# A change to a kernel

A Trainium2 kernel in raw Bass. Each change is traced through the code before it is run; then its result is given, and at the end why.

## The inputs

The reference program's inputs, by name, type and shape:

~~~text
L0_attn_x: float32 [4, 512, 256]
L0_attn_Wq: float32 [256, 512]
L0_attn_Wk: float32 [256, 128]
L0_attn_Wv: float32 [256, 128]
L0_attn_Wo: float32 [512, 256]
L0_attn_lambda_q1: float32 [16]
L0_attn_lambda_k1: float32 [16]
L0_attn_lambda_q2: float32 [16]
L0_attn_lambda_k2: float32 [16]
L0_attn_gn_w: float32 [512]
L0_attn_gn_b: float32 [512]
L0_ffn_router_w: float32 [8, 256]
L0_ffn_w_gate_up: float32 [8, 256, 1024]
L0_ffn_w_down: float32 [8, 512, 256]
L0_ffn_shared_gate_up: float32 [256, 1024]
L0_ffn_shared_down: float32 [512, 256]
~~~

## The kernel

This version passes the check below. Parts that the changes do not touch are left out, as marked.

~~~python
from contextlib import ExitStack
import numpy as np
import concourse.bass as bass
from concourse import mybir
F32 = mybir.dt.float32
BF16 = mybir.dt.bfloat16
I32 = mybir.dt.int32
ALU = mybir.AluOpType
ACT = mybir.ActivationFunctionType
AX = mybir.AxisListType
P = 128
B, T, D = 4, 512, 256
H, KV, DH = 16, 4, 16
HS = 2 * H
DV = 2 * DH
QT = T // P
DC = D // P
SLOTS = 6
QPART = (0, 0, 0, 1, 1, 2)
KPART = (0, 1, 2, 0, 1, 0)
KROWS = SLOTS * DH
MROWS = KROWS + 2
LAMBDA_INIT = 0.2
EPS = 1e-5
NEG = -1e30
BEGUN = 1
NP = 4
E, F = 8, 512
NTOK = B * QT
NROUTE = NTOK + E - 1
LOOPED = (NROUTE - 2) // 2
WUP = DC * 2 * F
WEXP = WUP + F // P * D
class Chain:
    def __init__(self, eng, sem):
        self.eng, self.sem, self.n, self.turns = eng, sem, 0, 0
    def link(self, ins):
        self.n += 1
        ins.then_inc(self.sem, 1)
        self.eng.wait_ge(self.sem, self.turns + self.n)
    def turn(self, head, per, done):
        assert self.n in (head, head + per), (self.n, head, per)
        self.n, self.turns = head, done * per
STEPS = [(qt, g, kt) for qt in range(QT) for g in range(KV) for kt in range(qt + 1)]
NSTEP = len(STEPS)
NUNIT = QT * KV
DIAG = [n for n, (qt, g, kt) in enumerate(STEPS) if kt == qt]
def banks(qt):
    per = max(1, QT // (qt + 1))
    return [list(range(i, i + per)) for i in range(0, HS, per)]
NBANK = [len(banks(qt)) for qt in range(QT)]
FIRST_ST = [min(n for n, s in enumerate(STEPS) if s[0] == qt) for qt in range(QT)]
LAST_ST = [max(n for n, s in enumerate(STEPS) if s[0] == qt) for qt in range(QT)]
def spread(count, lo, hi):
    at = {}
    for i in range(count):
        at.setdefault(lo + i * (hi - lo) // count, []).append(i)
    return at
BANKS_AT = {}
# ... lines 60 to 62 left out
TASKS = {n: [] for n in range(NSTEP)}
# ... lines 64 to 70 left out
PER_TILE = ("affine", "turn", "project", "x2", "retake", "logits")
SHARED = [(name, fc) for fc in range(F // P) for name in ("shared_gate", "shared_up")] + [("shared_down", t) for t in range(QT)]
# ... lines 73 to 81 left out
HEAD = [("v", 0, 0), ("banks", (0, 0, 8), 0), ("mt", 0, 0), ("banks", (1, 0, 16), 0), ("mt", 1, 0)]
BOUNDARY = [("v", 0, 0), ("norm", NUNIT - 1, 1)]
TAIL = [(_name, _arg, 1 if _name.startswith("late") else 0) for _name, _arg in (
# ... lines 85 to 90 left out
MISC_TASKS = ("v", "mt", "norm", "mean", "var", "turn", "project", "tail_project", "retake", "logits",
              "shared_gate", "shared_up", "shared_down")
def tasks_at(n, ahead, post):
    return [t for t in TASKS[n] if t[2] == 0 or (t[2] < 0 and ahead) or (t[2] > 0 and post and (ahead or t[:2] not in SHARED))]
def body_tasks(ahead, post):
    return [t for n in range(NSTEP) for t in tasks_at(n, ahead, post)]
def misc_count(tasks):
    return sum(t[0] in MISC_TASKS for t in tasks)
FIRST, TURN = HEAD + body_tasks(True, False), BOUNDARY + body_tasks(True, True)
MISC_HEAD, MISC_TURN = misc_count(FIRST), misc_count(TURN)
BANK_HEAD, BANK_TURN = sum(NBANK) + NBANK[0] + NBANK[1], sum(NBANK)
ST_HEAD, ST_PREP = 4, 4
ST_TURN = ST_PREP + NSTEP
LINKS = {"norm": 2, "mean": 1, "project": 2, "gate": 2}
POOL_TURN = 2 + QT
DVE_TURN = sum(LINKS.get(t[0], 0) for t in TURN) + QT
def turned_maxima(b, qt, back):
    tasks, before = (FIRST, 0) if isinstance(b, int) and b == 0 else (TURN, MISC_HEAD + (b - 1) * MISC_TURN)
    return before + misc_count(tasks[:tasks.index(("mt", qt, back)) + 1])
PREP = [("cos", 0), ("sin", 0), ("even", 0), ("odd", 0), ("cos", 1), ("sin", 1), ("rest", 0), ("even", 1), ("odd", 1),
        ("cos", 2), ("low", 0), ("sin", 2), ("rest", 1), ("even", 2), ("odd", 2), ("low", 1), ("rest", 2), ("low", 2)]
PREP_AT = {k: i for i, k in enumerate(PREP)}
PREP_DONE = {k: i + 1 for i, k in enumerate(PREP)}
NPREP = len(PREP)
WRITES = 5
PREP_FROM = 6
def build(nc, x, wqk, wv, wo, lams, gnw, gnb, cos_d, sin_d, ident_d, mask_d,
          router, w_up, w_down, s_up, s_down, counts_d, tokens_d, spare_d, out):
    q_parts = nc.dram_tensor("q_parts", (B, 2, DH // 2, 2, 16, 3, QT, P), BF16, kind="Internal").ap()
    k_parts = nc.dram_tensor("k_parts", (B, 2, P, 3, QT, P), BF16, kind="Internal").ap()
    mrows = nc.dram_tensor("max_rows", (B, QT, 2 * HS, P), BF16, kind="Internal").ap()
    gated_rows = nc.dram_tensor("gated_rows", (B, T, D), F32, kind="Internal").ap()
    sorted_rows = nc.dram_tensor("sorted_rows", (NROUTE * P, D), F32, kind="Internal").ap()
    token_rows = nc.dram_tensor("token_rows", ((NTOK + NROUTE) * P, D), F32, kind="Internal").ap()
    slot_tokens = nc.dram_tensor("slot_tokens", (NROUTE * P, 1), I32, kind="Internal").ap()
    ctx = ExitStack()
    with ctx:
        def sb(name, shape, dt=F32):
            return ctx.enter_context(nc.sbuf_tensor(name, shape, dt))
        def sem(name):
            return ctx.enter_context(nc.semaphore(name))
        w_exp = sb("w_exp", [P, E * WEXP])
        work = sb("work", [P, 11264])
        class Place:
            def __init__(self, tensor):
                self.tensor, self.at = tensor, 0
            def take(self, columns, dt=F32):
                a = self.tensor[:, self.at:self.at + columns]
                self.at += columns
                return a if dt == F32 else a.bitcast(dt)
        early = Place(w_exp)
        raw = early.take(3 * 2 * T).rearrange("p (a h t) -> p a h t", a=3, h=2)
        parts = early.take(3 * 3 * T, BF16).rearrange("p (a h s q t) -> p a h s q t", a=3, h=2, s=3, q=QT)
        k_near = early.take(2 * KV * P, BF16).rearrange("p (r q t) -> p r q t", q=2, r=2 * KV)
        q_stack = early.take(QT * HS * P // 2, BF16).rearrange("p (q r t) -> p q r t", q=QT, r=HS)
        k_stack = early.take(QT * KV * P, BF16).rearrange("p (r q t) -> p r q t", q=QT, r=2 * KV)
        vo_lam = early.take(QT * KV * 2 * DV).rearrange("p (t g d) -> p t g d", t=QT, g=KV)
        probs = early.take(NP * 2 * T).rearrange("p (n s t) -> p n s t", n=NP, s=2)
        assert early.at <= E * WEXP and 2 * WEXP <= 3 * 2 * T + 3 * 3 * T
        assert 4 * WEXP <= 3 * 2 * T + 3 * 3 * T + 2 * KV * P + 2 * HS * P // 2
        mine = Place(work)
        att = mine.take(QT * H * DV).rearrange("p (q h d) -> p q h d", q=QT, h=H)
        dev = mine.take(QT * H * DV).rearrange("p (q h d) -> p q h d", q=QT, h=H)
        sq = mine.take(QT * H * DV).rearrange("p (q h d) -> p q h d", q=QT, h=H)
        rot = sq.rearrange("p q h d -> p (q h d)").rearrange("p (a h t) -> p a h t", a=2, h=2)
        gated_out = sq[:, 0:2].rearrange("p q h d -> p (q h d)").rearrange("p (n d) -> p n d", n=QT)
        shared_silu = sq[:, 2].rearrange("p h d -> p (h d)")
        tail_silus = sq[:, 2:4].rearrange("p q h d -> p q (h d)")
        shared_hidT = dev.rearrange("p q h d -> p (q h d)").rearrange("p (c t) -> p c t", c=F // P)
        vo = mine.take(QT * KV * 2 * DV).rearrange("p (t g d) -> p t g d", t=QT, g=KV)
        xin = mine.take(QT * D).rearrange("p (n d) -> p n d", n=QT)
# ... lines 162 to 186 left out
        hid = theirs.take(2 * F).rearrange("p (u f) -> p u f", u=2)
        hidT = theirs.take(2 * F).rearrange("p (u c t) -> p u c t", u=2, c=F // P)
        tail_zT = att.rearrange("p q h d -> p (q h d)").rearrange("p (q r t) -> p q r t", q=QT, r=4)
        late_hidT = tables[:, 0:QT * T].rearrange("p (c t) -> p c t", c=F // P)
        late_silus = ol
        wv_sb = sb("wv_sb", [P, DC, P])
        w_sh = sb("w_sh", [P, WEXP])
        router_sb = sb("router_sb", [P, DC, E])
        gw = sb("gw", [P, 2 * H * DH])
        gb = sb("gb", [P, 2 * H * DH])
        ident = sb("ident", [P, P])
        identb = sb("identb", [P, P], BF16)
        mask_f = sb("mask_f", [P, P])
        mask = sb("mask", [P, P], BF16)
        before = sb("before", [P, P], BF16)
        onesb = sb("onesb", [P, P], BF16)
        lamv = sb("lamv", [P, 4, DH])
        lamp = sb("lamp", [P, 2, DH])
        lams2 = sb("lams2", [P, 2])
        lame = sb("lame", [P, 2])
        neglam = sb("neglam", [P, 1])
        mneg = sb("mneg", [P, QT, HS])
        msplit = sb("msplit", [P, 2, P], BF16)
        mT = sb("mT", [2 * HS, 2, P], BF16)
        rl = sb("rl", [P, 4, 2])
        o12 = sb("o12", [P, 4, 2, DV])
        head_tot = sb("head_tot", [P, H])
        head_sq = sb("head_sq", [P, H])
        head_var = sb("head_var", [P, H])
        head_rstd = sb("head_rstd", [P, H])
        scale_row = sb("scale_row", [P, H, DV])
        averager = sb("averager", [P, P])
        st6 = sb("st6", [P, 6])
        mv = sb("mv", [P, 2, 2])
        rstd = sb("rstd", [P, 2])
# ... lines 222 to 248 left out
        s_ps = ctx.enter_context(nc.psum_tensor("s_ps", [P, 2, T], F32))
        st_ps = ctx.enter_context(nc.psum_tensor("st_ps", [P, 2, 2, T], F32))
        pv_ps = ctx.enter_context(nc.psum_tensor("pv_ps", [P, T], F32))
        misc = ctx.enter_context(nc.psum_tensor("misc", [P, T], F32))
        consts_loaded = sem("consts_loaded")
        ident_loaded = sem("ident_loaded")
        wqk_loaded = sem("wqk_loaded")
        consts_ready = sem("consts_ready")
# ... lines 257 to 270 left out
        bank_full = sem("bank_full")
        bank_done = sem("bank_done")
# ... lines 273 to 280 left out
        split_done = sem("split_done")
# ... lines 282 to 346 left out
        NCONST = 13
        def raw_q(pair):
            return raw[:, pair].rearrange("p h (q t) -> p h q t", q=QT)
        def prepare(eng, what, pair, rotated):
            X = raw[:, pair]
# ... lines 352 to 363 left out
        START_POOL = [(what, 0) for what in ("cos", "sin", "even", "odd", "rest", "low")]
        START_DVE = ([(what, pair) for pair in (1, 2) for what in ("cos", "sin", "even", "odd")]
                     + [(what, pair) for what in ("rest", "low") for pair in (1, 2)])
        START_CASTS = (1, 0, 2)
        def started(op):
            of, steps = (start_pool, START_POOL) if op[1] == 0 else (start_dve, START_DVE)
            return of, steps.index(op) + 1
# ... lines 371 to 383 left out
        def st_at(b, k, prep):
            return ST_HEAD + b * ST_TURN + (ST_PREP if prep else 0) + k + 1
        def prep_slot(b, k):
            return k + 1 if b is None else ST_HEAD + b * ST_TURN + k + 1
        class Misc:
            def __init__(self):
                self.n, self.turns = 0, 0
            def next(self):
                self.n += 1
                return self.turns + self.n
            def turn(self, head, per, done):
                assert self.n in (head, head + per), (self.n, head, per)
                self.n, self.turns = head, done * per
        def store_parts(engine, nb, pair, first=0, end=3, written=parts_written):
            if pair == 2:
                engine.dma_start(k_parts[nb, :, :, first:end].rearrange("h r s q t -> r h (s q t)"),
                                 parts[:, pair, :, first:end].rearrange("p h s q t -> p h (s q t)")).then_inc(written, 16)
            else:
                for h in range(2):
                    engine.dma_start(q_parts[nb, h, :, pair, :, first:end].rearrange("j r s q t -> j r (s q t)"),
                                     parts[:, pair, h, first:end].rearrange("p s q t -> p (s q t)")).then_inc(written, 16)
        @block.sync
        def _(sp):
            def load_x(b):
                sp.dma_start(xin[:], x[b].rearrange("(n p) d -> p n d", p=P)).then_inc(x_loaded, 16)
            sp.dma_start(ident[:], ident_d).then_inc(ident_loaded, 16)
            load_x(0)
            sp.dma_start(wqk_sb[:], wqk.rearrange("(c p) a h m -> p c a h m", p=P)).then_inc(wqk_loaded, 16)
            sp.dma_start(cos[:], cos_d).then_inc(consts_loaded, 16)
            sp.dma_start(sin[:], sin_d).then_inc(consts_loaded, 16)
            sp.dma_start(mask_f[:], mask_d).then_inc(consts_loaded, 16)
            sp.dma_start(wv_sb[:], wv.rearrange("(c p) m -> p c m", p=P)).then_inc(consts_loaded, 16)
            sp.dma_start(wo_sb[:], wo.rearrange("(c p) m -> p c m", p=P)).then_inc(consts_loaded, 16)
            for i, v in enumerate(lams):
                sp.dma_start(lamv[:, i, :], v.unsqueeze(0).to_broadcast([P, DH])).then_inc(consts_loaded, 16)
            sp.dma_start(gw[:], gnw.unsqueeze(0).to_broadcast([P, T])).then_inc(consts_loaded, 16)
            sp.dma_start(gb[:], gnb.unsqueeze(0).to_broadcast([P, T])).then_inc(consts_loaded, 16)
            sp.dma_start(router_sb[:], router.rearrange("(c p) e -> p c e", p=P)).then_inc(consts_loaded, 16)
            sp.dma_start(counts[:], counts_d.unsqueeze(0).to_broadcast([P, E + NTOK + NROUTE])).then_inc(consts_loaded, 16)
            sp.dma_start(w_sh[:, 0:WUP].rearrange("p (c n) -> p c n", c=DC), s_up.rearrange("(c p) n -> p c n", p=P)).then_inc(shared_loaded, 16)
            sp.dma_start(w_sh[:, WUP:WEXP].rearrange("p (c n) -> p c n", c=F // P), s_down.rearrange("(c p) n -> p c n", p=P)).then_inc(shared_loaded, 16)
            sp.dma_start(tokens[:], tokens_d).then_inc(tokens_ready, 16)
            sp.dma_start(slot_tokens, spare_d).then_inc(tokens_ready, 16)
            sp.wait_ge(zero_ready, 1)
            sp.dma_start(sorted_rows.rearrange("(n p) d -> p n d", p=P), zero_row.unsqueeze(1).to_broadcast([P, NROUTE, D])).then_inc(zeroed, 16)
            def await_parts(b, slots, part):
                if isinstance(b, int) and b == 0:
                    sp.wait_ge(start_written, WRITES * 16)
                    if all(part[s] == 0 for s in slots):
                        return
                sp.wait_ge(parts_written, (b + 1) * WRITES * 16)
            def load_q(b, qt, used, slots=range(SLOTS)):
                if used is not None:
                    sp.wait_ge(st_full, used)
                await_parts(b, slots, QPART)
                for s in slots:
                    sp.dma_start(q_stack[s * DH:(s + 1) * DH, qt],
                                 q_parts[b, :, :, :, :, QPART[s], qt].rearrange("h j a r t -> (h j) (a r) t")
                                 ).then_inc(q_loaded[qt], 16)
            def load_k(b):
                await_parts(b, range(SLOTS), KPART)
                for s in range(SLOTS):
                    sp.dma_start(k_stack[s * DH:(s + 1) * DH],
                                 k_parts[b, :, :, KPART[s]].rearrange("h (j r) q t -> (h j) r q t", j=8)[:, 0:2 * KV]
                                 ).then_inc(k_loaded, 16)
            def load_near(b, slots=range(SLOTS)):
                await_parts(b, slots, KPART)
                for s in slots:
                    sp.dma_start(k_near[s * DH:(s + 1) * DH],
                                 k_parts[b, :, :, KPART[s], 0:2].rearrange("h (j r) q t -> (h j) r q t", j=8)[:, 0:2 * KV]
                                 ).then_inc(near_loaded, 16)
            def max_rows(b, qt, fills):
                sp.wait_ge(misc_done, fills)
                sp.dma_start(mrows[b, qt], mT[:, qt % 2, :]).then_inc(max_stored, 16)
                sp.wait_ge(max_stored, (b * QT + qt + 1) * 16)
                sp.dma_start(q_stack[KROWS:MROWS, qt, :, :],
                             mrows[b, qt].rearrange("(m r) t -> m r t", m=2)).then_inc(max_loaded[qt], 16)
            def load_residual(b):
                sp.wait_ge(x2_done, BEGUN + b * QT)
                sp.dma_start(xres[:], x[b].rearrange("(n p) d -> p n d", p=P)).then_inc(xres_loaded, 16)
            def load_experts(first, end):
                for e in range(first, end):
                    w = w_exp[:, e * WEXP:(e + 1) * WEXP]
                    sp.dma_start(w[:, 0:WUP].rearrange("p (c n) -> p c n", c=DC), w_up[e].rearrange("(c p) n -> p c n", p=P)).then_inc(experts_loaded, 16)
                    sp.dma_start(w[:, WUP:WEXP].rearrange("p (c n) -> p c n", c=F // P), w_down[e].rearrange("(c p) n -> p c n", p=P)).then_inc(experts_loaded, 16)
            def store_gated(b):
                sp.wait_ge(gated_done, b + 1)
                sp.dma_start(gated_rows[b].rearrange("(n p) d -> p n d", p=P), gated_out[:]).then_inc(gated_stored, 16)
            def body(b, prep, post):
                if prep and post:
                    sp.wait_ge(st_full, prep_slot(b - 1, 0))
                    load_x(b + 1)
                if post:
                    sp.wait_ge(st_full, st_at(b - 1, NSTEP - 1, True))
                    load_k(b)
                    load_q(b, 3, None)
                if post:
                    load_residual(b - 1)
                max_rows(b, 2, turned_maxima(b, 2, 0))
                max_rows(b, 3, turned_maxima(b, 3, 0))
                if prep:
                    load_q(b + 1, 0, st_at(b, LAST_ST[0], prep))
                    sp.wait_ge(st_full, st_at(b, LAST_ST[1], prep))
                    load_near(b + 1)
                    load_q(b + 1, 1, None)
                    load_q(b + 1, 2, st_at(b, LAST_ST[2], prep))
                if not prep:
                    load_experts(0, 2)
                    sp.wait_ge(st_full, st_at(b, LAST_ST[1], prep))
                    load_experts(2, 4)
                if post:
                    store_gated(b - 1)
                if prep:
                    max_rows(b + 1, 0, turned_maxima(b, 0, -1))
                    max_rows(b + 1, 1, turned_maxima(b, 1, -1))
# ... lines 499 to 525 left out
            def load_tile(i, pair, r):
                if not (isinstance(pair, int) and pair == 0):
                    sp.wait_ge(turned, i - 1)
                sp.dma_start(xe[:, r], sorted_rows[bass.ds(i * P, P), :]).then_inc(tile_loaded[r], 16)
            def routed_turn(k, r):
                load_tile(2 * k + r, k, r)
# ... lines 532 to 536 left out
            sp.wait_ge(tokens_scattered, NTOK * 16)
            sp.dma_start(rows_of[:], slot_tokens.rearrange("(n p) o -> p (n o)", p=P), allow_slow_non_contiguous=True).then_inc(rows_of_loaded, 16)
            with sp.Fori(2, LOOPED) as k:
                for r in range(2):
# ... lines 541 to 552 left out
        def _(pe):
# ... lines 554 to 575 left out
                                                        start=(c == 0), stop=(c == DC - 1))
                    last.then_inc(st_full, 1)
            def score_bank(b, qt, i):
                v = bank.next()
                if not (isinstance(v, int) and v <= 2):
                    pe.wait_ge(bank_done, v - 2)
                rows = banks(qt)[i]
                w = (qt + 1) * P
                keys = k_near if qt < 2 else k_stack
                for n, hs in enumerate(rows):
                    gs = hs // 4
                    o = s_ps[:, (i % 2), n * w:(n + 1) * w]
                    nc.tensor.matmul(o, q_stack[0:KROWS, qt, hs, :], keys[0:KROWS, gs, 0:qt + 1, :], start=True, stop=False)
                    last = nc.tensor.matmul(o[:, w - P:w], identb[:], mask[:], start=False, stop=True)
                last.then_inc(bank_full, 1)
            def await_stacks(b, qt):
                pe.wait_ge(q_loaded[qt], (b + 1) * SLOTS * 16)
                if qt == 0:
                    pe.wait_ge(near_loaded, (b + 1) * SLOTS * 16)
                if qt == 2:
                    pe.wait_ge(k_loaded, (b + 1) * SLOTS * 16)
            def task(name, arg, b):
                if name == "banks":
                    qt, lo, hi = arg
                    await_stacks(b, qt)
                    for i in range(lo, hi):
# ... lines 602 to 636 left out
                elif name == "mt":
                    pe.wait_ge(split_done, b * QT + arg + 1)
                    last = nc.tensor.transpose(misc[:, 0:P // 2].bitcast(BF16), msplit[:, arg % 2, :], identb[:])
                elif name == "norm":
# ... lines 641 to 678 left out
            def scores(b, n, prep):
                qt, g, kt = STEPS[n]
                v = st_at(b, n, prep)
                if n == FIRST_ST[qt]:
                    pe.wait_ge(max_loaded[qt], (b + 1) * 16)
                pe.wait_ge(st_done, v - 2)
                for s in range(2):
                    gs = 2 * g + s
                    last = nc.tensor.matmul(st_ps[:, n % 2, s, :], (k_near if qt < 2 else k_stack)[0:MROWS, gs, kt, :],
                                            q_stack[0:MROWS, qt, gs * 4:gs * 4 + 4, :], start=True, stop=True)
                last.then_inc(st_full, 1)
# ... lines 690 to 703 left out
            def body(b, prep_next, post):
                if prep_next:
                    prep(b)
                scores(b, 0, prep_next)
                scores(b, 1, prep_next)
                for n in range(NSTEP):
                    if n + 2 < NSTEP:
                        scores(b, n + 2, prep_next)
                    now = [x for x in BANKS_AT.get(n, []) if x[2] == 0 or prep_next]
                    for part in (0, 1):
                        if part == 1 and n > 0:
                            weigh(b, n - 1, prep_next)
                        for qt, i, back in (now[:(len(now) + 1) // 2], now[(len(now) + 1) // 2:])[part]:
                            if i == 0:
                                await_stacks(b - back, qt)
                            score_bank(b - back, qt, i)
                    for name, arg, back in tasks_at(n, prep_next, post):
                        task(name, arg, b - back)
                weigh(b, NSTEP - 1, prep_next)
            def boundary(b):
                for name, arg, back in BOUNDARY:
                    task(name, arg, b - back)
            pe.wait_ge(ident_loaded, 16)
            prep(None)
            pe.wait_ge(consts_loaded, NCONST * 16)
            pe.wait_ge(consts_ready, 2)
            for name, arg, _ in HEAD:
                task(name, arg, 0)
# ... lines 732 to 745 left out
            nc.tensor.matmul(misc[:, 0:NTOK * E], before[:], chosenb[:], start=True, stop=True)
            nc.tensor.matmul(misc[:, NTOK * E:2 * NTOK * E], onesb[:], chosenb[:], start=True, stop=True).then_inc(ranked, 1)
            for fc in range(F // P):
                for half, done in ((0, tail_silu), (1, tail_hid)):
# ... lines 750 to 765 left out
            def turn_tile(pair, r):
                i = 2 * pair + r
                pe.wait_ge(tile_loaded[r], (pair + 1) * 16)
                if not (isinstance(i, int) and i == 0):
                    pe.wait_ge(turned_done, i)
                for ch in range(DC):
                    last = nc.tensor.transpose(s_ps[:, 0, ch * P:(ch + 1) * P], xe[:, r, ch * P:(ch + 1) * P], ident[:])
                last.then_inc(turned, 1)
            def up(pair, r, e):
                i = 2 * pair + r
                pe.wait_ge(turned_done, i + 1)
                if not (isinstance(i, int) and i < 2):
                    pe.wait_ge(hid_done, BEGUN + i - 1)
                for half in range(2):
                    for ch in range(DC):
                        w = w_exp[:, bass.ds(e * WEXP + ch * 2 * F + half * F, F)]
                        last = nc.tensor.matmul(st_ps[:, r, half, :], xeT[:, r, ch, :], w, start=(ch == 0), stop=(ch == DC - 1))
                last.then_inc(up_full, 1)
            def turn_hidden(pair, r):
                i = 2 * pair + r
                pe.wait_ge(hid_done, BEGUN + i + 1)
                if not (isinstance(i, int) and i == 0):
                    pe.wait_ge(hidT_done, BEGUN + i)
                for ch in range(F // P):
                    last = nc.tensor.transpose(s_ps[:, 1, ch * P:(ch + 1) * P], hid[:, r, ch * P:(ch + 1) * P], ident[:])
                last.then_inc(hid_turned, 1)
            def down(pair, r, e):
                i = 2 * pair + r
                pe.wait_ge(hidT_done, BEGUN + i + 1)
                if not (isinstance(i, int) and i < 1):
                    pe.wait_ge(down_done, BEGUN + i)
                for fc in range(F // P):
                    w = w_exp[:, bass.ds(e * WEXP + WUP + fc * D, D)]
                    last = nc.tensor.matmul(pv_ps[:, 0:D], hidT[:, r, fc, :], w, start=(fc == 0), stop=(fc == F // P - 1))
                last.then_inc(down_full, 1)
            def owner_of(i):
                return pe.value_load(owner[0:1, bass.ds(i, 1)], min_val=0, max_val=E - 1)
# ... lines 803 to 807 left out
            def routed_turn(k, r):
                i = 2 * k + r
                static = isinstance(i, int)
                turn_hidden(k, r)
                if not (static and i + 1 >= NROUTE):
                    up(k + r, 1 - r, owner_of(i + 1))
                if not (static and i + 2 >= NROUTE):
                    turn_tile(k + 1, r)
                down(k, r, owner_of(i))
# ... lines 817 to 822 left out
        def _(act):
            m = Misc()
            def evacuate(b, k):
                act.wait_ge(st_full, prep_slot(b, k))
                if k == 0:
                    nc.scalar.copy(xT[:], st_ps[:, 0]).then_inc(st_done, 1)
                else:
                    nc.scalar.copy(raw[:, k - 1], st_ps[:, k % 2]).then_inc(st_done, 1)
            def cast(nb, part, pair):
                if part == 0:
                    act.wait_ge(parts_written, nb * WRITES * 16)
                    act.wait_ge(prep_done, (nb - 1) * NPREP + PREP_DONE[("odd", pair)])
                    nc.scalar.copy(parts[:, pair, :, 0], raw_q(pair)).then_inc(high_done, 1)
                else:
                    act.wait_ge(prep_done, (nb - 1) * NPREP + PREP_DONE[("rest", pair)])
                    nc.scalar.copy(parts[:, pair, :, 1], raw_q(pair)).then_inc(mid_done, 1)
            def write_parts(nb, pair):
                act.wait_ge(prep_done, (nb - 1) * NPREP + PREP_DONE[("low", pair)])
                store_parts(act, nb, pair)
# ... lines 842 to 846 left out
            def task(name, arg, b):
# ... lines 848 to 860 left out
                if name == "top":
                    act.wait_ge(top_found, b + 1)
                    nc.scalar.activation(gate[:, 0], top_now[:], ACT.Exp, scale=-1.0).then_inc(gate_exp, 1)
                if name not in MISC_TASKS:
                    return
# ... lines 866 to 871 left out
                if name == "v":
# ... lines 873 to 876 left out
                    nc.scalar.copy(vo[:, :, :, 0:DV], values)
                    nc.scalar.activation(vo_lam[:, :, :, 0:DV], values, ACT.Copy, scale=neglam[:]).then_inc(misc_done, 1)
                elif name == "turn":
                    act.wait_ge(misc_full, v)
# ... lines 881 to 884 left out
            def body(b, prep, post):
                if prep:
                    for k in range(4):
                        evacuate(b, k)
                for n in range(NSTEP):
                    qt, g, kt = STEPS[n]
                    v = st_at(b, n, prep)
                    act.wait_ge(st_full, v)
                    if n >= NP or (isinstance(b, int) and b > 0):
                        act.wait_ge(pv_step, b * NSTEP + n + 1 - NP)
                    nc.scalar.activation(probs[:, n % NP], st_ps[:, n % 2], ACT.Exp, scale=float(DH) ** -0.5).then_inc(st_done, 1)
                    if n >= 2:
                        finish_unit(b, n - 2)
                    for name, arg, back in tasks_at(n - 1, prep, post) if n else []:
                        task(name, arg, b - back)
                    for what, part, pair in casts_at.get(n, []) if prep else []:
                        if what == "cast":
                            cast(b + 1, part, pair)
                        else:
                            write_parts(b + 1, pair)
                for name, arg, back in tasks_at(NSTEP - 1, prep, post):
                    task(name, arg, b - back)
                finish_unit(b, NSTEP - 1)
            def finish_unit(b, n):
                qt, g, kt = STEPS[n]
                if kt != qt:
                    return
                u = qt * KV + g
                act.wait_ge(pv_step, b * NSTEP + n + 1)
                nc.scalar.copy(ol[:, u % 2], pv_ps[:]).then_inc(pv_done, 1)
# ... lines 915 to 928 left out
            def boundary(b):
                for name, arg, back in BOUNDARY:
                    task(name, arg, b - back)
# ... lines 932 to 941 left out
            for fc in range(F // P):
                act.wait_ge(tail_full, 2 * fc + 1)
                if fc >= 2:
                    act.wait_ge(tail_hid, fc - 1)
                nc.scalar.activation(tail_silus[:, fc % 2], s_ps[:, 0], ACT.Silu).then_inc(tail_silu, 1)
            def take_tile(pair, r):
                act.wait_ge(turned, 2 * pair + r + 1)
                nc.scalar.copy(xeT[:, r], s_ps[:, 0, 0:D].rearrange("p (c t) -> p c t", c=DC)).then_inc(turned_done, 1)
            def make_silu(pair, r):
                act.wait_ge(up_full, 2 * pair + r + 1)
                nc.scalar.activation(silu[:, r], st_ps[:, r, 0, :], ACT.Silu).then_inc(silu_done, 1)
            def take_hidden(pair, r):
                act.wait_ge(hid_turned, 2 * pair + r + 1)
                nc.scalar.copy(hidT[:, r], s_ps[:, 1].rearrange("p (c t) -> p c t", c=F // P)).then_inc(hidT_done, 1)
            take_tile(0, 0)
            make_silu(0, 0)
            take_tile(0, 1)
            def routed_turn(k, r):
                i = 2 * k + r
                static = isinstance(i, int)
                take_hidden(k, r)
                if not (static and i + 1 >= NROUTE):
                    make_silu(k + r, 1 - r)
                if not (static and i + 2 >= NROUTE):
                    take_tile(k + 1, r)
# ... lines 967 to 977 left out
        def _(pool):
# ... lines 979 to 996 left out
            def task(name, arg, b):
# ... lines 998 to 1003 left out
                elif name == "affine":
                    z = dev[:, arg].rearrange("p h d -> p (h d)")
                    c.link(nc.gpsimd.tensor_tensor(z, z, scale_row[:].rearrange("p h d -> p (h d)"), ALU.mult))
                    nc.gpsimd.tensor_tensor(z, z, gb[:], ALU.add).then_inc(scaled, 1)
                elif name in ("project", "tail_project"):
                    pool.wait_ge(y_var, b * QT + arg + 1)
                    nc.gpsimd.tensor_tensor(rstd[:, arg % 2:arg % 2 + 1], mv[:, arg % 2, 1:2], halfneg[:], ALU.pow).then_inc(y_rstd, 1)
            def body(b, prep_next, post):
                for n in range(NSTEP):
                    qt, g, kt = STEPS[n]
                    if kt == qt:
                        pool.wait_ge(st_done, st_at(b, n, prep_next))
                        pool.sem_inc(exps_taken, 1)
                        e = probs[:, n % NP].rearrange("p s (r q) -> p (s r) q", r=4)
                        nc.gpsimd.affine_select(out=e, in_=e, compare_op=ALU.is_ge, fill=0.0, base=0,
                                                pattern=[[0, 8], [1, P]], channel_multiplier=-1).then_inc(diag_done, 1)
                    if n >= 1:
                        for name, arg, back in tasks_at(n - 1, prep_next, post):
                            task(name, arg, b - back)
                    if prep_next and 0 <= n - PREP_FROM < NPREP:
                        prep(b + 1, PREP[n - PREP_FROM])
                for name, arg, back in tasks_at(NSTEP - 1, prep_next, post):
                    task(name, arg, b - back)
            c.link(nc.gpsimd.memset(halfneg[:], -0.5))
            pool.wait_ge(consts_loaded, NCONST * 16)
            c.link(nc.gpsimd.tensor_scalar(gw[:], gw[:], 1.0 - LAMBDA_INIT, None, ALU.mult))
            c.link(nc.gpsimd.tensor_scalar(gb[:], gb[:], 1.0 - LAMBDA_INIT, None, ALU.mult))
# ... lines 1031 to 1057 left out
            def final_rstd_of(g):
                pool.wait_ge(final_var, g + 1)
                nc.gpsimd.tensor_tensor(rstdf[:, g * 4:(g + 1) * 4], mvf[:, g * 4:(g + 1) * 4, 1], halfneg[:].to_broadcast([P, 4]),
                                        ALU.pow).then_inc(final_rstd, 1)
            for g in (2, 3):
# ... lines 1063 to 1065 left out
                rows = slice(g * 4, (g + 1) * 4)
                nc.gpsimd.tensor_tensor(x2[:, rows], x2[:, rows], gated[g], ALU.add).then_inc(pool_added, 1)
                if g == 2:
                    final_rstd_of(0)
            for g in range(1, 4):
                final_rstd_of(g)
        @block.vector
        def _(dve):
            c = Chain(dve, dve_chain)
            m = Misc()
            bank = Misc()
            def maximum(qt, i):
                v = bank.next()
                rows = banks(qt)[i]
                dve.wait_ge(bank_full, v)
                w = (qt + 1) * P
                nc.vector.tensor_reduce(out=mneg[:, qt, rows[0]:rows[-1] + 1],
                                        in_=s_ps[:, i % 2, 0:len(rows) * w].rearrange("p (r k) -> p r k", r=len(rows)),
                                        axis=AX.X, op=ALU.max, negate=True).then_inc(bank_done, 1)
                if i == NBANK[qt] - 1:
                    dve.wait_ge(bank_done, v)
                    c.link(nc.vector.tensor_copy(msplit[:, qt % 2, 0:HS], mneg[:, qt]))
                    nc.vector.tensor_tensor(msplit[:, qt % 2, HS:2 * HS], mneg[:, qt], msplit[:, qt % 2, 0:HS],
                                            ALU.subtract).then_inc(split_done, 1)
            def task(name, arg, b, ahead=False, last_batch=False):
                if name == "banks":
                    for i in range(arg[1], arg[2]):
                        maximum(arg[0], i)
                if name in MISC_TASKS:
                    v = m.next()
                if name == "mt":
                    dve.wait_ge(misc_full, v)
                    if not (isinstance(b, int) and b == 0 and arg < 2):
                        dve.wait_ge(max_stored, (b * QT + arg - 1) * 16)
                    nc.vector.tensor_copy(mT[:, arg % 2, :], misc[0:2 * HS, 0:P // 2].bitcast(BF16)).then_inc(misc_done, 1)
                elif name == "norm":
                    qt, g = divmod(arg, KV)
                    dve.wait_ge(misc_full, v)
                    t = misc[:].rearrange("p (r s d) -> p r s d", r=4, s=2)
                    c.link(nc.vector.reciprocal(rl[:], t[:, :, :, DV]))
                    nc.vector.tensor_tensor(o12[:], t[:, :, :, 0:DV], rl[:].unsqueeze(3).to_broadcast([P, 4, 2, DV]), ALU.mult).then_inc(misc_done, 1)
                    dve.wait_ge(misc_done, v)
                    c.link(nc.vector.tensor_tensor(att[:, qt, g * 4:g * 4 + 4, :], o12[:, :, 0], o12[:, :, 1], ALU.add))
                elif name == "sum":
                    nc.vector.tensor_reduce(out=head_tot[:], in_=att[:].rearrange("p q h d -> p h q d"), axis=AX.XY,
                                            op=ALU.add).then_inc(summed, 1)
                elif name == "mean":
                    dve.wait_ge(misc_full, v)
# ... lines 1114 to 1122 left out
                elif name == "sum_squares":
                    dve.wait_ge(squared, b + 1)
                    nc.vector.tensor_reduce(out=head_sq[:], in_=sq[:].rearrange("p q h d -> p h q d"), axis=AX.XY,
                                            op=ALU.add).then_inc(squares_summed, 1)
                elif name == "var":
                    dve.wait_ge(misc_full, v)
                    nc.vector.tensor_scalar(head_var[:], misc[:, 0:H], EPS, None, ALU.add).then_inc(misc_done, 1)
                    dve.wait_ge(misc_done, v)
                    dve.sem_inc(att_var, 1)
                elif name in ("project", "tail_project"):
                    dve.wait_ge(misc_full, v)
                    if arg == 0:
                        dve.wait_ge(xres_loaded, (b + 1) * 16)
                    nc.vector.tensor_tensor(y[:, arg % 2], misc[:, 0:D], xres[:, arg], ALU.add).then_inc(misc_done, 1)
                    dve.wait_ge(misc_done, v)
                    c.link(nc.vector.bn_stats(st6[:], y[:, arg % 2]))
                    dve.sem_inc(stats_taken, 1)
                    c.link(nc.vector.bn_aggr(mv[:, arg % 2], st6[:]))
                    nc.vector.tensor_scalar(mv[:, arg % 2, 1:2], mv[:, arg % 2, 1:2], EPS, None, ALU.add).then_inc(y_var, 1)
                elif name == "x2":
                    dve.wait_ge(y_rstd, b * QT + arg + 1)
                    nc.vector.tensor_scalar(x2[:, bass.ds(b * QT + arg, 1), :], y[:, arg % 2:arg % 2 + 1], mv[:, arg % 2, 0:1],
                                            rstd[:, arg % 2:arg % 2 + 1], ALU.subtract, ALU.mult).then_inc(x2_kept, 1)
                    dve.wait_ge(x2_kept, b * QT + arg + 1)
                    nc.vector.tensor_scalar(y[:, arg % 2], y[:, arg % 2], mv[:, arg % 2, 0:1],
                                            rstd[:, arg % 2:arg % 2 + 1], ALU.subtract, ALU.mult).then_inc(x2_done, 1)
                elif name == "logits":
                    dve.wait_ge(misc_full, v)
                    nc.vector.tensor_copy(logits_now[:, arg], misc[:, 0:E])
                    nc.vector.tensor_copy(logits[:, bass.ds(b * QT + arg, 1), :], misc[:, 0:E].unsqueeze(1)).then_inc(misc_done, 1)
                elif name == "late_up":
                    dve.wait_ge(late_full, 2 * arg + 2)
                    dve.wait_ge(late_silu, arg + 1)
                    nc.vector.tensor_tensor(late_hidT[:, arg], late_silus[:, arg % 2], s_ps[:, 1], ALU.mult).then_inc(late_hid, 1)
                elif name == "late_down":
                    dve.wait_ge(late_full, 2 * (F // P) + arg + 1)
                    rows = x2[:, b * QT + arg]
                    nc.vector.tensor_tensor(rows, rows, s_ps[:, arg % 2, 0:D], ALU.add).then_inc(late_added, 1)
                elif name == "affine" and last_batch:
                    if arg == 0:
                        dve.wait_ge(scale_ready, B)
                    z = dev[:, arg].rearrange("p h d -> p (h d)")
                    c.link(nc.vector.tensor_tensor(z, z, scale_row[:].rearrange("p h d -> p (h d)"), ALU.mult))
                    nc.vector.tensor_tensor(z, z, gb[:], ALU.add).then_inc(scaled, 1)
                elif name == "shared_up":
                    dve.wait_ge(misc_full, v)
                    nc.vector.tensor_tensor(shared_hidT[:, arg], shared_silu, misc[:], ALU.mult).then_inc(misc_done, 1)
                elif name == "shared_down":
                    dve.wait_ge(misc_full, v)
                    rows = x2[:, bass.ds(b * QT + arg, 1), :]
                    nc.vector.tensor_tensor(rows, rows, misc[:, 0:D].unsqueeze(1), ALU.add).then_inc(misc_done, 1)
                elif name == "top":
                    dve.wait_ge(misc_done, m.turns + m.n)
                    nc.vector.tensor_reduce(out=top_now[:], in_=logits_now[:], axis=AX.X, op=ALU.max).then_inc(top_found, 1)
                elif name == "gate":
                    dve.wait_ge(gate_exp, b + 1)
# ... lines 1179 to 1182 left out
                    nc.vector.tensor_tensor(gated_out[:], x2[:, bass.ds(b * QT, QT), :], gate[:, 1].unsqueeze(2).to_broadcast([P, QT, D]),
                                            ALU.mult).then_inc(gated_done, 1)
            def body(b, ahead, post):
                for n in range(NSTEP):
                    for qt, i, back in BANKS_AT.get(n, []):
                        if back == 0 or ahead:
                            maximum(qt, i)
                    for name, arg, back in tasks_at(n, ahead, post):
                        task(name, arg, b - back, ahead)
            def boundary(b):
                for name, arg, back in BOUNDARY:
                    task(name, arg, b - back)
            for begun in (x2_done, hid_done, hidT_done, down_done):
                dve.sem_inc(begun, BEGUN)
            dve.sem_inc(gated_stored, BEGUN * 16)
            nc.vector.memset(zero_row, 0.0).then_inc(zero_ready, 1)
            c.link(nc.vector.memset(onesb[:], 1.0))
            c.link(nc.vector.memset(msplit[:, :, 2 * HS:P], 0.0))
            c.link(nc.vector.memset(averager[:], 1.0 / (T * DV)))
            c.link(nc.vector.memset(vo[:, :, :, DV:2 * DV], 1.0))
            c.link(nc.vector.memset(vo_lam[:, :, :, DV:2 * DV], 1.0))
            c.link(nc.vector.memset(k_stack[KROWS:P], 1.0))
            c.link(nc.vector.memset(k_near[KROWS:P], 1.0))
            dve.wait_ge(consts_loaded, NCONST * 16)
            nc.vector.tensor_copy(identb[:], ident[:]).then_inc(consts_ready, 1)
            nc.vector.tensor_copy(mask[:], mask_f[:]).then_inc(consts_ready, 1)
            c.link(nc.vector.tensor_scalar(before[:], mask_f[:], 0.0, None, ALU.is_lt))
            c.link(nc.vector.tensor_tensor(lamp[:], lamv[:, 0:4:2, :], lamv[:, 1:4:2, :], ALU.mult))
            nc.vector.tensor_reduce(out=lams2[:], in_=lamp[:], axis=AX.X, op=ALU.add).then_inc(lam_summed, 1)
            dve.wait_ge(lam_exp, 1)
            c.link(nc.vector.tensor_tensor(neglam[:], lame[:, 1:2], lame[:, 0:1], ALU.subtract))
            nc.vector.tensor_scalar(neglam[:], neglam[:], -LAMBDA_INIT, None, ALU.add).then_inc(lam_ready, 1)
            start_prepare(dve, nc.vector, START_DVE, start_dve, att[:].rearrange("p q h d -> p (q h d)").rearrange("p (a h t) -> p a h t", a=2, h=2))
            for name, arg, _ in HEAD:
                task(name, arg, 0)
            body(0, True, False)
            head = c.n
            dve.wait_ge(zeroed, 16)
            with dve.Fori(1, B - 1) as b:
                m.turn(MISC_HEAD, MISC_TURN, b - 1)
                bank.turn(BANK_HEAD, BANK_TURN, b - 1)
                c.turn(head, DVE_TURN, b - 1)
                boundary(b)
                body(b, True, True)
            m.turn(MISC_HEAD, MISC_TURN, B - 2)
            bank.turn(BANK_HEAD, BANK_TURN, B - 2)
            c.turn(head, DVE_TURN, B - 2)
            boundary(B - 1)
            body(B - 1, False, True)
            for name, arg, back in TAIL:
                task(name, arg, B - 1 - back, last_batch=True)
# ... lines 1234 to 1277 left out
            for fc in range(F // P):
                dve.wait_ge(tail_full, 2 * fc + 2)
                dve.wait_ge(tail_silu, fc + 1)
                nc.vector.tensor_tensor(shared_hidT[:, fc], tail_silus[:, fc % 2], s_ps[:, 1], ALU.mult).then_inc(tail_hid, 1)
            for t in range(QT):
                dve.wait_ge(tail_full, 2 * (F // P) + t + 1)
                rows = x2[:, (B - 1) * QT + t]
                nc.vector.tensor_tensor(rows, rows, s_ps[:, t % 2, 0:D], ALU.add).then_inc(tail_added, 1)
            def make_hidden(pair, r):
                i = 2 * pair + r
                dve.wait_ge(silu_done, i + 1)
                nc.vector.tensor_tensor(hid[:, r], silu[:, r], st_ps[:, r, 1, :], ALU.mult).then_inc(hid_done, 1)
            def take_routed(pair, r):
                i = 2 * pair + r
                dve.wait_ge(down_full, i + 1)
                if not (isinstance(pair, int) and pair == 0):
                    dve.wait_ge(routed_stored[r], pair * 16)
                nc.vector.tensor_copy(yo[:, r], pv_ps[:, 0:D]).then_inc(down_done, 1)
            def routed_turn(k, r):
                i = 2 * k + r
                if not (isinstance(i, int) and i + 1 >= NROUTE):
                    make_hidden(k + r, 1 - r)
                take_routed(k, r)
# ... lines 1301 to 1308 left out
            def final_shift(g):
                dve.wait_ge(final_rstd, g + 1)
                rows = slice(g * 4, (g + 1) * 4)
                c.link(nc.vector.tensor_scalar(shift[:, rows], mvf[:, rows, 0], -1.0, None, ALU.mult))
                nc.vector.tensor_tensor(shift[:, rows], shift[:, rows], rstdf[:, rows], ALU.mult).then_inc(final_shifted, 1)
            for g in range(4):
                dve.wait_ge(gathered[g], 16)
# ... lines 1316 to 1327 left out
                c.link(ins)
                nc.vector.tensor_scalar(mvf[:, rows, 1], mvf[:, rows, 1], EPS, None, ALU.add).then_inc(final_var, 1)
                if g >= 1:
                    final_shift(g - 1)
            final_shift(3)
def kernel(**inputs):
# ... lines 1334 to 1356 left out
    t = {n: nc.dram_tensor(n + "_in", v.shape, mybir.dt.from_np(v.dtype), kind="ExternalInput").ap() for n, v in arrays.items()}
    out = nc.dram_tensor("out", (B, T, D), F32, kind="ExternalOutput").ap()
# ... lines 1359 to 1364 left out
~~~

## The check

Each version is built for the chip and then run in the instruction-level simulator with its race detector on. The run must end, and the outputs must be finite and agree with the reference within bounds. A version can fail by a data race, a semaphore race, a deadlock, NaN or inf, wrong values, a read of memory that it has not written, or a refusal by the build. The simulator fills memory that was never written with NaN and refuses most reads of bytes that still belong to an earlier tile.

## Change 1, to the kernel above

~~~diff
--- before.py
+++ after.py
@@ -103,7 +103,7 @@
 ST_TURN = ST_PREP + NSTEP
 LINKS = {"norm": 2, "mean": 1, "project": 2, "gate": 2}
 POOL_TURN = 2 + QT
-DVE_TURN = sum(LINKS.get(t[0], 0) for t in TURN) + QT
+DVE_TURN = sum(LINKS.get(t[0], 0) for t in TURN) + QT + 2
 def turned_maxima(b, qt, back):
     tasks, before = (FIRST, 0) if isinstance(b, int) and b == 0 else (TURN, MISC_HEAD + (b - 1) * MISC_TURN)
     return before + misc_count(tasks[:tasks.index(("mt", qt, back)) + 1])
@@ -146,6 +146,7 @@
         k_stack = early.take(QT * KV * P, BF16).rearrange("p (r q t) -> p r q t", q=QT, r=2 * KV)
         vo_lam = early.take(QT * KV * 2 * DV).rearrange("p (t g d) -> p t g d", t=QT, g=KV)
         probs = early.take(NP * 2 * T).rearrange("p (n s t) -> p n s t", n=NP, s=2)
+        masked = early.take(T, BF16).rearrange("p (u t) -> p u t", u=2)
         assert early.at <= E * WEXP and 2 * WEXP <= 3 * 2 * T + 3 * 3 * T
         assert 4 * WEXP <= 3 * 2 * T + 3 * 3 * T + 2 * KV * P + 2 * HS * P // 2
         mine = Place(work)
@@ -196,7 +197,6 @@
         gb = sb("gb", [P, 2 * H * DH])
         ident = sb("ident", [P, P])
         identb = sb("identb", [P, P], BF16)
-        mask_f = sb("mask_f", [P, P])
         mask = sb("mask", [P, P], BF16)
         before = sb("before", [P, P], BF16)
         onesb = sb("onesb", [P, P], BF16)
@@ -206,6 +206,9 @@
         lame = sb("lame", [P, 2])
         neglam = sb("neglam", [P, 1])
         mneg = sb("mneg", [P, QT, HS])
+        mpos = sb("mpos", [P, 2, HS])
+        mask_row = sb("mask_row", [P, T])
+        mask_f = mask_row[:, T - P:T]
         msplit = sb("msplit", [P, 2, P], BF16)
         mT = sb("mT", [2 * HS, 2, P], BF16)
         rl = sb("rl", [P, 4, 2])
@@ -411,7 +414,7 @@
             sp.dma_start(wqk_sb[:], wqk.rearrange("(c p) a h m -> p c a h m", p=P)).then_inc(wqk_loaded, 16)
             sp.dma_start(cos[:], cos_d).then_inc(consts_loaded, 16)
             sp.dma_start(sin[:], sin_d).then_inc(consts_loaded, 16)
-            sp.dma_start(mask_f[:], mask_d).then_inc(consts_loaded, 16)
+            sp.dma_start(mask_f, mask_d).then_inc(consts_loaded, 16)
             sp.dma_start(wv_sb[:], wv.rearrange("(c p) m -> p c m", p=P)).then_inc(consts_loaded, 16)
             sp.dma_start(wo_sb[:], wo.rearrange("(c p) m -> p c m", p=P)).then_inc(consts_loaded, 16)
             for i, v in enumerate(lams):
@@ -585,8 +588,9 @@
                 for n, hs in enumerate(rows):
                     gs = hs // 4
                     o = s_ps[:, (i % 2), n * w:(n + 1) * w]
-                    nc.tensor.matmul(o, q_stack[0:KROWS, qt, hs, :], keys[0:KROWS, gs, 0:qt + 1, :], start=True, stop=False)
-                    last = nc.tensor.matmul(o[:, w - P:w], identb[:], mask[:], start=False, stop=True)
+                    last = nc.tensor.matmul(o, q_stack[0:KROWS, qt, hs, :], keys[0:KROWS, gs, 0:qt + 1, :], start=True, stop=qt >= 2)
+                    if qt < 2:
+                        last = nc.tensor.matmul(o[:, w - P:w], identb[:], mask[:], start=False, stop=True)
                 last.then_inc(bank_full, 1)
             def await_stacks(b, qt):
                 pe.wait_ge(q_loaded[qt], (b + 1) * SLOTS * 16)
@@ -1079,6 +1083,18 @@
                 rows = banks(qt)[i]
                 dve.wait_ge(bank_full, v)
                 w = (qt + 1) * P
+                if qt >= 2:
+                    row = rows[0]
+                    nc.vector.tensor_tensor_reduce(out=masked[:, i % 2, 0:w], in0=s_ps[:, i % 2, 0:w], in1=mask_row[:, T - w:T],
+                                                   scale=1.0, scalar=NEG, op0=ALU.add, op1=ALU.max,
+                                                   accum_out=mpos[:, qt % 2, row:row + 1]).then_inc(bank_done, 1)
+                    if i == NBANK[qt] - 1:
+                        dve.wait_ge(bank_done, v)
+                        c.link(nc.vector.tensor_scalar(mneg[:, qt], mpos[:, qt % 2], -1.0, None, ALU.mult))
+                        c.link(nc.vector.tensor_copy(msplit[:, qt % 2, 0:HS], mneg[:, qt]))
+                        nc.vector.tensor_tensor(msplit[:, qt % 2, HS:2 * HS], mneg[:, qt], msplit[:, qt % 2, 0:HS],
+                                                ALU.subtract).then_inc(split_done, 1)
+                    return
                 nc.vector.tensor_reduce(out=mneg[:, qt, rows[0]:rows[-1] + 1],
                                         in_=s_ps[:, i % 2, 0:len(rows) * w].rearrange("p (r k) -> p r k", r=len(rows)),
                                         axis=AX.X, op=ALU.max, negate=True).then_inc(bank_done, 1)
@@ -1205,8 +1221,9 @@
             c.link(nc.vector.memset(k_near[KROWS:P], 1.0))
             dve.wait_ge(consts_loaded, NCONST * 16)
             nc.vector.tensor_copy(identb[:], ident[:]).then_inc(consts_ready, 1)
-            nc.vector.tensor_copy(mask[:], mask_f[:]).then_inc(consts_ready, 1)
-            c.link(nc.vector.tensor_scalar(before[:], mask_f[:], 0.0, None, ALU.is_lt))
+            nc.vector.tensor_copy(mask[:], mask_f).then_inc(consts_ready, 1)
+            c.link(nc.vector.memset(mask_row[:, 0:T - P], 0.0))
+            c.link(nc.vector.tensor_scalar(before[:], mask_f, 0.0, None, ALU.is_lt))
             c.link(nc.vector.tensor_tensor(lamp[:], lamv[:, 0:4:2, :], lamv[:, 1:4:2, :], ALU.mult))
             nc.vector.tensor_reduce(out=lams2[:], in_=lamp[:], axis=AX.X, op=ALU.add).then_inc(lam_summed, 1)
             dve.wait_ge(lam_exp, 1)
@@ -1218,7 +1235,7 @@
             body(0, True, False)
             head = c.n
             dve.wait_ge(zeroed, 16)
-            with dve.Fori(1, B - 1) as b:
+            for b in range(1, B - 1):
                 m.turn(MISC_HEAD, MISC_TURN, b - 1)
                 bank.turn(BANK_HEAD, BANK_TURN, b - 1)
                 c.turn(head, DVE_TURN, b - 1)
~~~

### Trace

1. The diff, hunk by hunk.
   - `DVE_TURN` grows by 2.
   - `masked` takes 512 fp32 columns of `w_exp` through `early`, viewed as bf16 `[P, 2, 512]`.
   - `mask_f` stops being a tensor. `mpos` `[P, 2, HS]` and `mask_row` `[P, 512]` are new, and `mask_f` is columns 384:512 of `mask_row`.
   - The mask DMA now writes that slice.
   - In `score_bank`, for qt 2 and 3, the mask matmul is dropped and the score matmul closes its own group in `s_ps`.
   - In `maximum`, for qt 2 and 3, a `tensor_tensor_reduce` reads `s_ps` and `mask_row`, and writes `masked` and `mpos`. A negation then writes `mneg`, and the split follows.
   - In the vector prologue, a linked memset of `mask_row[:, 0:384]` is added.
   - The vector engine's `Fori(1, B - 1)` becomes a Python loop over 1 and 2.

2. Chain count. Each `maximum` that closes a query tile used to make one link, so QT = 4 per turn. Tiles 2 and 3 now make two: `mneg`, then `msplit`. That gives 1+1+2+2 = 6 = QT + 2. BANKS_AT covers each tile once per turn, as `BANK_TURN = sum(NBANK)` says. The prologue memset adds one link before `head = c.n`, so it is absorbed in `head`. The assertion in `Chain.turn` holds.

3. Python loop. At b=1, `m.n` = MISC_HEAD and `turns` = 0. After the body `m.n` = MISC_HEAD + MISC_TURN. At b=2 the assertion accepts head + per, then n = head and turns = MISC_TURN. After the loop, `turn(..., B - 2)` sees head + per again and sets turns = 2*MISC_TURN. `bank` (BANK_HEAD, BANK_TURN) and `c` go the same way. Do integer values of b skip a wait? The printed test is `isinstance(b, int) and b == 0 and arg < 2` in "mt". The mt tasks of turn 1 have b 1 or 2 (back 0 or -1), so the wait on `max_stored` stays. `bass.ds(b * QT + arg, 1)` with integers is already used in `body(B - 1, False, True)`. Lines 1114 to 1122 and 1179 to 1182 are left out and are not judged. The other engines meet the vector engine only through rising semaphores, whose values are unchanged in the printed lines.

4. Space in `early`. raw 3072, parts 4608 (7680), k_near 1024 (8704), q_stack 8192 (16896), k_stack 2048 (18944), vo_lam 1024 (19968), probs 4096 (24064), masked 512 (24576). WEXP = 2048 + 1024 = 3072, and E * WEXP = 24576. The assertion `early.at <= E * WEXP` holds with equality. The other two assertions do not involve `masked`. Outside it, growth per partition is 2048 - 512 + 256 = 1792 bytes. The allocations of lines 162 to 186 and 222 to 248 are left out, so the total cannot be formed.

5. Does an expert's load overwrite `masked` while it is in use? `masked` lies at columns 24064:24576, inside expert 7. The printed body loads experts 0 to 3, columns below 12288. The load of expert 7 is in left-out lines. Its range also holds the last `probs` and part of the range `vo_lam`/`probs`, which the last `weigh` needs. The last `masked` write precedes `split_done`, the mt transpose, `misc_done`, `max_loaded[3]` and the scores of tile 3, so a load that is safe for the probabilities of tile 3 is also after `masked`.

6. Layout of the scores. For qt=2, `banks` gives per = max(1, 4 // 3) = 1. For qt=3, per = 1. So there are 32 banks each, with `rows = [i]`, and `row = rows[0]` covers the whole bank. w is 384 or 512, at most one 2 KiB bank. `start=True, stop=True` in one matmul is a complete group, and `last` is bound for `then_inc`. For qt 0 and 1, `stop=qt >= 2` is False and the mask matmul still follows.

7. Mask values. Rows of `s_ps` are queries and columns are keys; the old matmul added `mask[query, key]` to the last 128 columns. `mask_row[:, T - w:T]` for w=384 is columns 128:512, zeros in 256 and the mask in the last 128. For w=512 it is 384 zeros and the mask. Shapes of in0, in1 and out are all `[P, w]`. The sum is max-reduced starting from NEG, and every row has unmasked keys, so the maximum is finite. Does the bf16 `masked` cost accuracy? It is never read back. Even a rounded maximum would be only a common shift of the softmax row, carried by `msplit` to both numerator and denominator.

8. Operand legality. The Trainium skill's VectorE/PSUM rule permits at most one tensor input from PSUM; `s_ps` is that one and `mask_row` is in SBUF. The outputs are in SBUF, so the narrow PSUM write rule does not arise. `accum_out` is fp32 `[P, 1]`, and the reduction is a max, not a low-precision sum. The Trainium skill does not say how the builder checks this instruction's arguments; that remains a small uncertainty.

9. Who writes `mask_row`? Columns 384:512 come from the DMA, awaited by `dve.wait_ge(consts_loaded, NCONST * 16)`. The DMA count stays 13. Columns 0:384 come from the memset, whose `c.link` waits for completion. The first reduction of tile 2 is in `body(0, ...)`, well after. `before` and `mask` read the slice after the same wait. The memset touches disjoint columns.

10. Reuse of `masked[:, i % 2]`. Is the write at i+2 ordered after the one at i? Bank v+2 on the PE waits `bank_done >= v`, then raises `bank_full`, and the vector engine waits `bank_full, v + 2`. The earlier reduction has therefore finished. Between tiles, 32 is even and the slots stay in step with the bank parity that `s_ps` itself relies on. The same handshake orders the PE's overwrite of `s_ps` after the new read.

11. `mpos`. Columns 0 to 31 of slot qt % 2 are each written by one bank. At i=31 `dve.wait_ge(bank_done, v)` precedes the negation, and all 32 increments are this engine's, so every column has landed. The Trainium skill's DRAIN warning says a same-engine read after write needs a semaphore. The negation has one from `bank_done`, and the reads of `mneg` and `msplit` have `c.link`. The next batch rewrites `mpos` only after the linked negation.

12. `mneg` sign: mpos times -1.0 equals the old `negate=True` result. Its split and the `split_done` count, one per tile, are unchanged, so the PE's `b * QT + arg + 1` is still met.

13. Weighing. No printed wait loses its increment, and no new buffer is read before it is written. The riskiest new access is the rotating `masked` write together with its place at the very end of `w_exp`. It is closed by `pe.wait_ge(bank_done, v - 2)` followed by `dve.wait_ge(bank_full, v)`, and by the exact 24576 total. Residual risk is the unseen SBUF total and the builder's view of the fused reduction. The forecast is a pass.

Verdict before the run: it passes the check (chance of passing: 78 in 100).

### Result

The version passed the check. It also gave the right result on a Trainium2 chip.

## Why change 1 passed

A near version failed with a data race:

~~~text
RaceCondition: Single-core race (core 0)
WRITE(w_exp) without proper synchronization with prior op WRITE(w_exp) which is DVE instruction #59, but this WRITE is only synchronized with DVE instructions through #57.
Prior Instruction I-5599 : DVE TENSOR_TENSOR_REDUCE_ADD_MAX wait:S[bank_full]>=25 out=[dt.bfloat16@w_exp_set+48128:[[49152, 128], [1, 384]], dt.float32@mpos_set:[[64, 128], [1, 1]]] in=[dt.float32@s_ps_set:[[1024, 128], [1, 384]], dt.float32@mask_row_set+128:[[512, 128], [1, 384]], -1000000000000000000000000000000, 1] isa_opcode=174 verify=True op_name=TENSOR_TENSOR_REDUCE_ADD_MAX rd1_en=True subdim=0 shape=CustomDveShape.TTSS imm2=0.0 row=1 perf_max=0 stateful=False 
[cut]
~~~

From that version to this one:

~~~diff
--- before.py
+++ after.py
@@ -147,5 +147,5 @@
         vo_lam = early.take(QT * KV * 2 * DV).rearrange("p (t g d) -> p t g d", t=QT, g=KV)
         probs = early.take(NP * 2 * T).rearrange("p (n s t) -> p n s t", n=NP, s=2)
-        masked = early.take(T // 2, BF16)
+        masked = early.take(T, BF16).rearrange("p (u t) -> p u t", u=2)
         assert early.at <= E * WEXP and 2 * WEXP <= 3 * 2 * T + 3 * 3 * T
         assert 4 * WEXP <= 3 * 2 * T + 3 * 3 * T + 2 * KV * P + 2 * HS * P // 2
@@ -1086,5 +1086,5 @@
                 if qt >= 2:
                     row = rows[0]
-                    nc.vector.tensor_tensor_reduce(out=masked[:, 0:w], in0=s_ps[:, i % 2, 0:w], in1=mask_row[:, T - w:T],
+                    nc.vector.tensor_tensor_reduce(out=masked[:, i % 2, 0:w], in0=s_ps[:, i % 2, 0:w], in1=mask_row[:, T - w:T],
                                                    scale=1.0, scalar=NEG, op0=ALU.add, op1=ALU.max,
                                                    accum_out=mpos[:, qt % 2, row:row + 1]).then_inc(bank_done, 1)
~~~

The place most exposed is the scratch output `masked`, which every bank of query tiles 2 and 3 rewrites though nothing reads it. Before bank v the PE waits `pe.wait_ge(bank_done, v - 2)`, and the vector engine then waits `dve.wait_ge(bank_full, v)`. So the reduction of bank v is ordered after that of bank v - 2, but not after that of v - 1. Two halves chosen by `masked[:, i % 2, 0:w]` make the reuse distance two, exactly what this handshake covers.

The near version had one buffer, `masked[:, 0:w]`, so neighbouring banks wrote the same bytes. Its message names a prior write at `S[bank_full]>=25`, the first bank of tile 2 (8 + 16 banks come before it), at `w_exp` offset 48128 counted in bf16, which is fp32 column 24064. The later write was synchronized only through #57 while the prior one was #59; it is likely bank 26. The message is cut before naming it.

The deciding rule, that two writes of the same bytes on the vector engine need proper synchronization between them, comes from the message. The distance of two comes from the code. The near version was not run on a chip.

The trace in hindsight. The forecast was right, and step 10 decided it: bank v+2 on the PE waits `bank_done >= v`. Step 5 is false in part. It says expert 7's range holds "part of the range `vo_lam`/`probs`", but that range is columns 21504 to 24576 and `vo_lam` ends at 19968, so only `probs` and `masked` lie in it. Step 5 also rests on the left-out loads of experts 4 to 7, step 3 on left-out vector tasks, and steps 2 and 10 on the left-out filling of `BANKS_AT`. The totals recount: 24576 columns, 6 links, 1792 bytes. The result settles the doubts left in steps 4 and 8: the memory fits and the build accepts the fused reduction.

To carry over. When a change adds a scratch output to an instruction repeated behind a two-bank handshake, check how far back the wait reaches and rotate at least that many buffers, even if nothing reads the scratch.
